# Cross-attention, then a top-two mixture-of-experts feed-forward with a shared expert

A Trainium2 kernel in raw Bass, and a series of changes to it. Each change is traced through the code, then its result is given.

The kernel normalizes the tokens, runs masked cross-attention over four batches, routes every token to two of sixteen experts, and adds a shared feed-forward and the two expert results. In the expert loop the sync engine loads gathered rows and ring weights, and the tensor engine turns the rows and runs `up(n)` and `down(n)` for 47 tiles. The scalar engine applies `Silu` in `silu_tile(n)`, and the vector engine forms the hidden product in `hidden(n)` and the scaled output in `result(n)`. GpSimd scatters the finished rows back to DRAM. The tile buffers are rings in SBUF and banks of `ps`, and only semaphore counts such as `lin_mm`, `esilu_done`, `eh_done`, `ey_mm`, `y_summed` and `yo_done` order the engines.

## The inputs

The reference program's inputs, by name, type and shape:

~~~text
x: float32 [4, 512, 128]
ctx_1024: float32 [4, 154, 128]
mask_SxS2_ik0: int32 [512, 154]
L0_xattn_Wq: float32 [128, 128]
L0_xattn_bq: float32 [128]
L0_xattn_Wk: float32 [128, 128]
L0_xattn_bk: float32 [128]
L0_xattn_Wv: float32 [128, 128]
L0_xattn_bv: float32 [128]
L0_xattn_Wo: float32 [128, 128]
L0_xattn_bo: float32 [128]
L0_ffn_Wg: float32 [128, 16]
L0_ffn_W1: float32 [16, 128, 256]
L0_ffn_b1: float32 [16, 256]
L0_ffn_W11: float32 [16, 128, 256]
L0_ffn_b11: float32 [16, 256]
L0_ffn_W2: float32 [16, 256, 128]
L0_ffn_b2: float32 [16, 128]
L0_ffn_Ws1: float32 [128, 512]
L0_ffn_bs1: float32 [512]
L0_ffn_Ws11: float32 [128, 512]
L0_ffn_bs11: float32 [512]
L0_ffn_Ws2: float32 [512, 128]
L0_ffn_bs2: float32 [128]
~~~

## The kernel

This version passes the check below. Parts that the changes do not touch are left out, as marked.

~~~python
from contextlib import ExitStack
import concourse.bass as bass
from concourse import mybir
ALU = mybir.AluOpType
ACT = mybir.ActivationFunctionType
AX = mybir.AxisListType
F32 = mybir.dt.float32
F32R = mybir.dt.float32r
BF16 = mybir.dt.bfloat16
I32 = mybir.dt.int32
U32 = mybir.dt.uint32
P = 128
B, S, D = 4, 512, 128
NH, DK = 16, 8
SK = 154
SKP = 160
NG, HG = 4, 4
NE, H = 16, 256
NX = 18
NT = B * S // P
QT = S // P
TOK = B * S
EPS = 1e-5
MASKED = -float(2 ** 100)
BIG = 1e30
TILES = 2 * TOK // P + NE
SLOTS = TILES * P
RUN = TILES - 1
GROUPS = (0, 4, 5, 1, 6, 7, 2, 8, 9, 3, 10, 11)
FILL = 8
XW = D + 2
C_ID = 0
C_MQ = 128
C_MK = 129
C_SELM = 130
C_SELO = 134
C_EPS = 138
C_DESC = 139
C_UP = 155
C_T128 = 283
C_TILE = C_T128 + NE
C_SPARE = C_TILE + TILES
C_DEST = C_SPARE + TILES
C_QUAD = C_DEST + 2 * NT
C_ROW = C_QUAD + HG
C_FIRST = C_ROW + 1
C_LAST = C_FIRST + 1
C_END = C_LAST + 32
V_BQ, V_BK, V_B1, V_B11 = 0, 4, 8, 12
V_END = 16
CW = SKP + P
WE = 2 * H + 2 * D
WB = 2 * H + 4
WU = WB + D
RP = 5
RW = 8
RH = 5
LAG = 3
RF = 8
class Chain:
    def __init__(self, eng, sem):
        self.eng, self.sem, self.base, self.i, self.per, self.k = eng, sem, 0, 0, 0, 0
    def then(self, ins):
        self.k += 1
        ins.then_inc(self.sem, 1)
        self.eng.wait_ge(self.sem, self.i * self.per + (self.base + self.k))
    def enter(self, i, per, first):
        self.base, self.i, self.per, self.k = self.base + self.k - first * per, i, per, 0
    def leave(self, end):
        assert self.k == self.per, (self.k, self.per)
        self.base, self.i, self.per, self.k = self.base + end * self.per, 0, 0, 0
def reach(eng, sem, i, per, k):
    if isinstance(i, int) and i * per + k <= 0:
        return
    eng.wait_ge(sem, i * per + k)
def first_of(i):
    return isinstance(i, int) and i == 0
def block_of(n):
    return 4 * GROUPS[n // 4] + n % 4
def rung(n):
    return sum(block_of(i) >= NE for i in range(n))
def build(nc, x, ctx_t, wq, wk, wv, wo, mask_q, mask_k, bias_cols, bv_rows, bo_rows, bs_rows, wg,
          w_shared, w_up, w_down, consts, out):
    stack = ExitStack()
    with stack:
        def sb(name, shape, dt=F32):
            return stack.enter_context(nc.sbuf_tensor(name, shape, dt))
        def sem(name):
            return stack.enter_context(nc.semaphore(name))
        slot_dram = nc.dram_tensor("slot_rows", (SLOTS, XW), F32, kind="Internal").ap()
        result_dram = nc.dram_tensor("result_rows", (SLOTS + 2 * TOK, D), F32, kind="Internal").ap()
        w_dram = nc.dram_tensor("w_biased", (NE, P, WU), F32, kind="Internal").ap()
# ... lines 93 to 119 left out
        wr = sb("wr", [P, NE, WU])
        y_b = sb("y_b", [P, 2, D])
        attention = ExitStack()
        def sa(name, shape, dt=F32):
            return attention.enter_context(nc.sbuf_tensor(name, shape, dt))
# ... lines 125 to 138 left out
        v_all = sa("v_all", [P, 2, D])
        q_part, qs = sa("q_part", [P, 2, S], F32R), sa("qs", [P, NG, S], F32R)
        setup = ExitStack()
        def ss(name, shape, dt=F32):
            return setup.enter_context(nc.sbuf_tensor(name, shape, dt))
        wq_raw, wk_raw, wv_raw = ss("wq_raw", [P, NG * P]), ss("wk_raw", [P, NG * P]), ss("wv_raw", [P, D])
        mq_raw, mk_raw = ss("mq_raw", [P, QT, SK], I32), ss("mk_raw", [P, S], I32)
        setup.close()
        pf = sa("pf", [P, RP, S])
        o_s = sa("o_s", [P, S])
        rinv = sa("rinv", [P, QT, HG])
        on = sa("on", [P, QT, D])
        attention.close()
        te = sb("te", [1, TILES], I32)
        xg = sb("xg", [P, 2, 4, XW])
        wu = sb("wu", [P, RW, WU])
        x_t = sb("x_t", [P, 2, 4 * P])
        gate, dest = sb("gate", [P, TILES]), sb("dest", [P, TILES], U32)
        e_s, e_h = sb("e_s", [P, 4, H]), sb("e_h", [P, RH, H])
        yo = sb("yo", [P, 4, D])
        xo = sb("xo", [P, NT, 2, D])
        f_s, f_h = sb("f_s", [P, 2, S]), sb("f_h", [P, RF, S])
        ps = stack.enter_context(nc.psum_tensor("ps", [P, 8, 512], F32))
        Q_, M_, KS_, ST_, O_, T_ = 0, 1, 2, 4, 6, 7
        AB_, SUM_ = 2, (0, 6)
        TX_, A_, B_, Y_ = 0, 2, 4, 6
        (ld_x, ld_c, ld_w, ld_m, ld_ctx, ld_b, zeroed, dve_step, cleared, scanned, consts_done, whi_done, ln_var, ln_std, ln_step, normed, turned_mm, turned_hi, turned_lo, lgt_mm,
         xn_done, xt_done, xhi_done, xlo_done, ctx_hi_done, ctx_split, k_mm,
         k_part_done, k_stack_done, ks_done, ksl_done, v_mm, v_done, rinv_done, vx_done, vl_done, q_mm,
         q_part_done, qs_done, smax_mm, max_done, mt_mm, qmax_done, st_mm, exp_done, pv_mm, os_done, ot_mm,
         on_done, ont_mm, ont_done, x1_mm, x1_done, w_split, lg_done, ex_in, ex_done, copied, sel_done,
         rank_mm, rank_read, slots_done, sent, tile_known, te_summed, te_mm, a_mm, b_mm, silu_done, h_done, w2_mm,
         x2_done, tx_mm, xgt_done, meta_done, gate_mm, lin_mm, esilu_done, eh_done,
         ey_mm, yo_done, out_done, stored, ld_wk, ld_wq, ld_xr, ld_cr, ld_wr, pool_cleared, bias_done, wlo_done, scaled, wk_split, biased, w_kept, y_summed, ld_d) = (sem(n) for n in (
            "ld_x ld_c ld_w ld_m ld_ctx ld_b zeroed dve_step cleared scanned "
            "consts_done whi_done ln_var ln_std ln_step normed turned_mm turned_hi turned_lo lgt_mm "
            "xn_done xt_done xhi_done xlo_done ctx_hi_done ctx_split k_mm k_part_done "
            "k_stack_done ks_done ksl_done v_mm v_done rinv_done vx_done vl_done q_mm q_part_done qs_done smax_mm "
            "max_done mt_mm qmax_done st_mm exp_done pv_mm os_done ot_mm on_done ont_mm ont_done x1_mm x1_done "
            "w_split lg_done ex_in ex_done copied sel_done rank_mm rank_read slots_done sent tile_known te_summed te_mm a_mm b_mm "
            "silu_done h_done w2_mm x2_done tx_mm xgt_done meta_done "
            "gate_mm lin_mm esilu_done eh_done ey_mm yo_done out_done stored ld_wk ld_wq ld_xr ld_cr ld_wr pool_cleared bias_done wlo_done scaled wk_split biased w_kept y_summed ld_d").split())
        ld_f = [sem(f"ld_f{par}") for par in range(2)]
        ld_g = [sem(f"ld_g{par}") for par in range(2)]
        ld_u = [sem(f"ld_u{r}") for r in range(RW)]
        ld_r = [sem(f"ld_r{c}") for c in range(B)]
        returned = [sem(f"returned{r}") for r in range(4)]
        ident = cst[:, C_ID:C_ID + P]
        def up_weights(n):
            e = block_of(n)
            return wr[:, e, :] if e < NE else wu[:, rung(n) % RW, :]
        block = stack.enter_context(nc.Block())
        @block.sync
        def _(sp):
# ... lines 193 to 212 left out
            sp.dma_start(slot_dram.rearrange("(p a s) n -> p a (s n)", p=P, s=FILL),
                         zero[:, :].unsqueeze(1).to_broadcast([P, TILES // FILL, FILL * XW])).then_inc(zeroed, 16)
            rows = slot_dram.rearrange("(g j p) n -> g p j n", p=P, j=4)
            def load_rows(g):
                if g >= 2:
                    sp.wait_ge(tx_mm, g - 1)
                    sp.wait_ge(meta_done, g - 1)
                sp.dma_start(xg[:, g % 2, :, :], rows[GROUPS[g]]).then_inc(ld_g[g % 2], 16)
            ring = [n for n in range(RUN) if block_of(n) >= NE]
            def load_weights(d):
                n = block_of(ring[d])
                e = sp.value_load(te[0:1, n:n + 1], min_val=0, max_val=NE - 1)
                if d >= RW:
                    sp.wait_ge(yo_done, ring[d - RW] + 1)
                sp.dma_start(wu[:, d % RW, :], w_dram[bass.ds(e, 1), :, :].rearrange("a p n -> (a p) n")
                             ).then_inc(ld_u[d % RW], 16)
# ... lines 229 to 237 left out
            d = RW
            for n in range(RUN):
                if n % 4 == 1 and n // 4 + 3 < TILES // 4:
                    load_rows(n // 4 + 3)
# ... lines 242 to 244 left out
            for r in range(4):
                sp.wait_ge(returned[r], (RUN - r + 3) // 4 * 16)
            pairs = result_dram[SLOTS:SLOTS + 2 * TOK, :].rearrange("(p t k) d -> p t k d", t=NT, k=2)
            for c in range(B):
# ... lines 249 to 255 left out
        def _(dve):
            chain = Chain(dve, dve_step)
            link = chain.then
            def statistics(tiles, rows):
                for t, row in zip(tiles, rows):
                    last = dve.bn_stats(bn[:, t, :], row)
                return last
            def block_statistics(c):
                tiles = range(QT * c, QT * c + QT)
                link(statistics(tiles, (xs[:, t, :] for t in tiles)))
                for t in tiles:
                    last = dve.bn_aggr(mv[:, t, :], bn[:, t, :])
                return last
            def scales(count, cols):
                dve.wait_ge(ln_std, count)
                link(dve.reciprocal(rstd[:, cols], std[:, cols]))
                dve.scalar_tensor_tensor(out=nmr[:, cols], in0=mv[:, cols, 0], scalar=-1.0, in1=rstd[:, cols],
                                         op0=ALU.mult, op1=ALU.mult).then_inc(scaled, 1)
            def norm_block(c):
                for t in range(QT):
                    last = dve.tensor_scalar(xn_b[:, t, :], xs[:, t, :], rstd[:, t:t + 1], nmr[:, t:t + 1],
                                             ALU.mult, ALU.add)
                last.then_inc(xn_done, 1)
            def batch_rows(b, nb, q):
                return xs[:, bass.ds((b + nb) * QT + q, 1), :].rearrange("p a d -> p (a d)")
            def batch_statistics(b, nb):
                reach(dve, x1_done, b, 1, nb + 1)
# ... lines 283 to 300 left out
            def batch_low(b, nb):
                reach(dve, turned_hi, b, 1, nb + 1)
                tok = bass.ds((b + nb) * S, S)
                dve.tensor_tensor(x_lo[:, tok], ps[:, T_, :], x_hi[:, tok].bitcast(F32), ALU.subtract).then_inc(turned_lo, 1)
            def four(v, b):
                return v[:, QT * b:QT * b + QT]
            def four_rows(v, b):
                return four(v, b).unsqueeze(2).to_broadcast([P, QT, NE])
            desc = cst[:, C_DESC:C_DESC + NE].unsqueeze(1).to_broadcast([P, QT, NE])
            def largest(b, of, m, one):
                tiles = slice(QT * b, QT * b + QT)
                link(dve.tensor_reduce(four(m, b), of[:, tiles, :], AX.X, ALU.max))
                link(dve.tensor_tensor(one[:, tiles, :], of[:, tiles, :], four_rows(m, b), ALU.is_equal))
            def first_of_largest(b, one):
                tiles = slice(QT * b, QT * b + QT)
                link(dve.tensor_tensor(one[:, tiles, :], one[:, tiles, :], desc, ALU.mult))
                link(dve.tensor_reduce(four(mi, b), one[:, tiles, :], AX.X, ALU.max))
                link(dve.tensor_tensor(one[:, tiles, :], four_rows(mi, b), desc, ALU.is_equal))
            def read_logits(b):
                tiles = slice(QT * b, QT * b + QT)
                dve.wait_ge(lgt_mm, b + 1)
                parts = ps[:, M_, 0:2 * QT * NE].rearrange("p (t a e) -> p t a e", a=2, e=NE)
                link(dve.tensor_copy(lg[:, tiles, :], parts[:, :, 0, :]))
                dve.tensor_tensor(lg[:, tiles, :], parts[:, :, 1, :], lg[:, tiles, :], ALU.add).then_inc(lg_done, 1)
# ... lines 325 to 347 left out
            def per_row(v):
                return v.unsqueeze(1).to_broadcast([P, QT, NE])
            def slots(b, step):
                tiles = slice(QT * b, QT * b + QT)
# ... lines 352 to 380 left out
            def next_blocks(b):
                dve.tensor_scalar(thr[:, b + 1, :], nb[:, b + 1, :], float(P), None, ALU.mult)
                link(dve.scalar_tensor_tensor(out=q_step[:, :], in0=delta[:, b, :], scalar=0.0, in1=q_jump[:, b, :],
                                              op0=ALU.is_gt, op1=ALU.mult))
                link(dve.tensor_tensor(q_last[:, b + 1, :], q_last[:, b, :], q_step[:, :], ALU.add))
            def tile_experts():
                link(dve.tensor_scalar(past[:, :, :], end[:, :, :], cst[:, C_ROW:C_ROW + 1], None, ALU.is_le))
                link(dve.tensor_reduce(te_part[:, :], past[:, :, :], AX.X, ALU.add))
                link(dve.scalar_tensor_tensor(out=te_one[:, 0:B], in0=past[:, :, NE - 1], scalar=-float(NE), in1=te_part[:, :],
                                              op0=ALU.mult, op1=ALU.add))
                dve.tensor_reduce(te_col[:, :], te_one[:, :], AX.X, ALU.add).then_inc(te_summed, 1)
            def low_block(c):
                dve.wait_ge(xhi_done, c + 1)
                dve.tensor_tensor(x_lo[:, c * S:(c + 1) * S], ps[:, T_, :],
                                  x_hi[:, c * S:(c + 1) * S].bitcast(F32), ALU.subtract).then_inc(xlo_done, 1)
            dve.memset(mpad[:, :, :, :], 0.0)
            for v, first in ((cum, 0), (nb, 1), (thr, P)):
                dve.memset(v[:, 0, :], float(first))
            dve.wait_ge(ld_x, 16)
            block_statistics(0).then_inc(ln_var, 1)
# ... lines 401 to 422 left out
            def other_lows():
                dve.wait_ge(whi_done, 4)
                for hi, lo, raw in ((wv_hi[:, :], wv_lo[:, :], wv_raw[:, :]),
                                    (wg_hl[:, 0:NE], wg_hl[:, NE:2 * NE], wg_s[:, :])):
                    last = dve.tensor_tensor(lo, raw, hi.bitcast(F32), ALU.subtract)
                last.then_inc(wlo_done, 1)
# ... lines 429 to 435 left out
            def empty_rows():
                link(dve.tensor_reduce(row_nan[:, :], mq_b[:, :, :], AX.X, ALU.max))
                link(dve.tensor_scalar(row_any[:, :], row_nan[:, :], 0.0, None, ALU.is_equal))
                link(dve.reciprocal(row_inv[:, :], row_any[:, :]))
                link(dve.tensor_tensor(row_nan[:, :], row_any[:, :], row_inv[:, :], ALU.mult))
                link(dve.tensor_scalar(row_nan[:, :], row_nan[:, :], -1.0, None, ALU.add))
            def add_bias(q):
                rows = xs[:, :, :].rearrange("p (b q) d -> p b q d", q=QT)[:, :, q, :]
                return dve.scalar_tensor_tensor(out=rows, in0=rows, scalar=row_nan[:, q:q + 1],
                                                in1=bor[:, :].unsqueeze(1).to_broadcast([P, B, D]),
                                                op0=ALU.add, op1=ALU.add)
            def key_stack(b, m):
                reach(dve, k_part_done, b, 4, m + 1)
                reach(dve, ks_done, b, 16, 4 * m - 4)
                dve.scalar_tensor_tensor(out=k_stack[:, m % 2, :], in0=ps[:, Q_, 0:SKP],
                                         scalar=vec[:, V_BK + m % 4:V_BK + m % 4 + 1], in1=k_part[:, m % 2, :].bitcast(F32),
                                         op0=ALU.add, op1=ALU.subtract).then_inc(k_stack_done, 1)
# ... lines 453 to 458 left out
            def row_max(b, m, q):
                for a in range(2):
                    reach(dve, smax_mm, b, 32, 8 * m + 2 * q + a + 1)
                    dve.tensor_reduce(mpad[:, m % 2, q, 96 + 2 * a:98 + 2 * a],
                                      ps[:, KS_ + a, 0:2 * SK].rearrange("p (c k) -> p c k", c=2),
                                      AX.X, ALU.max, negate=True).then_inc(max_done, 1)
            def normalize(b, m):
                reach(dve, ot_mm, b, 4, m + 1)
# ... lines 467 to 480 left out
            def add_attention(b, nb):
                reach(dve, x1_mm, b, 1, nb + 1)
                tiles = bass.ds((b + nb) * QT, QT)
                dve.tensor_tensor(xs[:, tiles, :], ps[:, T_, :].rearrange("p (q d) -> p q d", q=QT), xs[:, tiles, :],
                                  ALU.add).then_inc(x1_done, 1)
            def add_biases(i):
                rows = wr[:, 4 * i:4 * i + 4, WB:WB + D]
                dve.tensor_tensor(rows, rows, bsr[:, :].unsqueeze(1).to_broadcast([P, 4, D]), ALU.add).then_inc(biased, 1)
            def batch(b):
                last = b == B - 1
# ... lines 491 to 590 left out
            def add_shared(c):
                dve.wait_ge(w2_mm, 2 * c + 2)
                rows = xs[:, QT * c:QT * c + QT, :]
                dve.tensor_tensor(rows, ps[:, SUM_[c % 2], :].rearrange("p (q d) -> p q d", q=QT), rows,
                                  ALU.add).then_inc(x2_done, 1)
            def publish_tiles():
                dve.wait_ge(te_mm, 1)
                dve.tensor_copy(te[:, :], ps[0:1, M_, 0:TILES]).then_inc(tile_known, 1)
# ... lines 599 to 626 left out
            tile_experts()
            linear_half(9)
            add_shared(0)
            publish_tiles()
            for k in range(10, 16):
                linear_half(k)
                if k == 13:
                    add_shared(1)
            add_shared(2)
            add_shared(3)
            def meta(g):
                dve.wait_ge(ld_g[g % 2], 16 * (g // 2) + 16)
                cols = slice(4 * g, 4 * g + 4)
                dve.tensor_copy(gate[:, cols].unsqueeze(2), xg[:, g % 2, :, D:D + 1])
                dve.tensor_tensor(dest[:, cols].unsqueeze(2), xg[:, g % 2, :, D + 1:D + 2],
                                  cst[:, C_SPARE + 4 * g:C_SPARE + 4 * g + 4].unsqueeze(2),
                                  ALU.max).then_inc(meta_done, 1)
            def hidden(n):
                dve.wait_ge(esilu_done, 2 * n + 2)
                if n >= RH:
                    dve.wait_ge(ey_mm, n - RH + 1)
                for c in range(2):
                    cols = slice(P * c, P * c + P)
                    dve.scalar_tensor_tensor(out=e_h[:, n % RH, cols], in0=ps[:, A_ + n % 4, H + P * c:H + P * c + P],
                                             scalar=up_weights(n)[:, 2 * H + 2 + c:2 * H + 3 + c], in1=e_s[:, n % 4, cols],
                                             op0=ALU.add, op1=ALU.mult).then_inc(eh_done, 1)
            def result(n):
                dve.wait_ge(ey_mm, n + 1)
                dve.wait_ge(meta_done, n // 4 + 1)
                if n >= 4:
                    dve.wait_ge(returned[n % 4], 16 * (n // 4))
                dve.tensor_tensor(y_b[:, n % 2, :], ps[:, Y_ + n % 2, 0:D], up_weights(n)[:, WB:WB + D],
                                  ALU.add).then_inc(y_summed, 1)
                dve.wait_ge(y_summed, n + 1)
                dve.tensor_scalar(yo[:, n % 4, :], y_b[:, n % 2, :], gate[:, n:n + 1], None,
                                  ALU.mult).then_inc(yo_done, 1)
            meta(0)
            for n in range(RUN + LAG):
                if n < RUN:
                    hidden(n)
                if n >= LAG:
                    result(n - LAG)
                if n % 4 == 2 and n // 4 + 1 < TILES // 4:
                    meta(n // 4 + 1)
            for c in range(B):
                dve.wait_ge(ld_r[c], 16)
                rows = xs[:, QT * c:QT * c + QT, :]
                link(dve.tensor_tensor(rows, rows, xo[:, QT * c:QT * c + QT, 0, :], ALU.add))
                dve.tensor_tensor(rows, rows, xo[:, QT * c:QT * c + QT, 1, :], ALU.add).then_inc(out_done, 1)
        @block.gpsimd
        def _(pool):
            def key_stacks(b, m):
                reach(pool, k_stack_done, b, 4, m + 1)
                reach(pool, st_mm, b, 20, 5 * m + 5 - 20)
                for j in range(HG):
                    pool.tensor_scalar(ks[:, HG * (m % 4) + j, :], k_stack[:, m % 2, :],
                                       cst[:, C_SELM + j:C_SELM + j + 1],
                                       cst[:, C_SELO + j:C_SELO + j + 1], ALU.mult, ALU.add).then_inc(ks_done, 1)
                reach(pool, ks_done, b, 16, 4 * m + 4)
                pool.tensor_tensor(ksl[:, m % 4, :, :], ks[:, HG * (m % 4):HG * (m % 4) + HG, P:SKP].bitcast(F32),
                                   cst[:, C_LAST:C_LAST + 32].unsqueeze(1).to_broadcast([P, HG, 32]),
                                   ALU.add).then_inc(ksl_done, 1)
            def context_low(b):
                pool.wait_ge(ctx_hi_done, b + 1)
                pool.tensor_tensor(c_lo[:, :], ctx_s[:, b, :], c_hi[:, :].bitcast(F32), ALU.subtract).then_inc(ctx_split, 1)
            def values(b, m):
                reach(pool, v_done, b, 1, m // 4 + 1)
                reach(pool, pv_mm, b, 20, 5 * m + 5 - 20)
                cols = slice(32 * (m % 4), 32 * (m % 4) + 32)
                pool.tensor_copy(vx[:, HG * (m % 4):HG * (m % 4) + HG, 0:DK],
                                 v_all[:, 0, cols].rearrange("p (h d) -> p h d", d=DK)).then_inc(vx_done, 1)
                pool.tensor_tensor(vl[:, m % 4, :, 0:DK],
                                   v_all[:, 1, cols].rearrange("p (j d) -> p j d", d=DK),
                                   cst[:, C_QUAD:C_QUAD + HG].unsqueeze(2).to_broadcast([P, HG, DK]),
                                   ALU.mult).then_inc(vl_done, 1)
            def split_weights(e):
                pool.wait_ge(ld_f[e], 16)
                pool.tensor_copy(w[:, e, 0, :], w_raw[:, e, 0:2 * H]).then_inc(w_split, 1)
                pool.wait_ge(w_split, 2 * e + 1)
                pool.tensor_tensor(w[:, e, 1, :], w_raw[:, e, 0:2 * H], w[:, e, 0, :].bitcast(F32), ALU.subtract).then_inc(w_split, 1)
# ... lines 707 to 744 left out
            send(B - 1, range(2 * QT))
            for n in range(RUN):
                pool.wait_ge(yo_done, n + 1)
                pool.indirect_dma_start(out=result_dram[:, :],
                                        out_offset=bass.IndirectOffsetOnAxis(ap=dest[:, n:n + 1], axis=0),
                                        in_=yo[:, n % 4, :], in_offset=None).then_inc(returned[n % 4], 16)
        @block.scalar
        def _(act):
            def std_dev(cols):
                act.activation(std[:, cols], mv[:, cols, 1], ACT.Sqrt, bias=cst[:, C_EPS:C_EPS + 1]).then_inc(ln_std, 1)
            def batch_std(b, nb):
                reach(act, ln_var, b, 1, nb + 3)
                std_dev(slice(0, QT))
            def batch_high(b, nb):
                reach(act, turned_mm, b, 1, nb + 1)
                act.activation(x_hi[:, bass.ds((b + nb) * S, S)], ps[:, T_, :], ACT.Copy).then_inc(turned_hi, 1)
            def copy_rows(b, nb):
                for k in range(2):
                    last = act.activation(xr[k][:, bass.ds((b + nb) * QT, QT), 0:D], xn_b[:, :, :], ACT.Copy)
                last.then_inc(copied, 1)
            def gate_exp(b):
                act.wait_ge(ex_in, b + 1)
                act.activation(ex[:, QT * b:QT * b + QT], m2[:, QT * b:QT * b + QT], ACT.Exp).then_inc(ex_done, 1)
# ... lines 768 to 775 left out
            def high_block(c):
                act.wait_ge(xt_done, c + 1)
                act.activation(x_hi[:, c * S:(c + 1) * S], ps[:, T_, :], ACT.Copy).then_inc(xhi_done, 1)
# ... lines 779 to 788 left out
            def k_hi(b, m):
                reach(act, k_mm, b, 4, m + 1)
                reach(act, k_stack_done, b, 4, m - 1)
                act.activation(k_part[:, m % 2, :], ps[:, Q_, 0:SKP], ACT.Identity, bias=mbk[:, m % 4:m % 4 + 1],
                               scale=cst[:, C_MK:C_MK + 1]).then_inc(k_part_done, 1)
            def q_hi(b, m):
                reach(act, q_mm, b, 4, m + 1)
                reach(act, qs_done, b, 4, m - 1)
                act.activation(q_part[:, m % 2, :], ps[:, Q_, :], ACT.Identity, bias=mbq[:, m % 4:m % 4 + 1],
                               scale=cst[:, C_MQ:C_MQ + 1]).then_inc(q_part_done, 1)
            def q_max_rows(b, m):
                reach(act, mt_mm, b, 4, m + 1)
                act.activation(qs[96:128, m % 4, :], ps[96:128, M_, :], ACT.Copy).then_inc(qmax_done, 1)
            def exponent(b, g, t):
                n = 5 * g + t
                reach(act, st_mm, b, 20, n + 1)
                reach(act, pv_mm, b, 20, n + 1 - RP)
                act.activation(pf[:, n % RP, :], ps[:, ST_ + n % 2, :], ACT.Exp, scale=DK ** -0.5).then_inc(exp_done, 1)
            def context_high(b, nb):
                reach(act, k_mm, b, 4, 4 * nb)
                reach(act, v_mm, b, 1, nb)
                act.activation(c_hi[:, :], ctx_s[:, bass.ds(b + nb, 1), :].rearrange("p a n -> p (a n)"),
                               ACT.Copy).then_inc(ctx_hi_done, 1)
            def outputs(b, g):
                reach(act, pv_mm, b, 20, 5 * g + 5)
                reach(act, ot_mm, b, 4, g)
                act.activation(o_s[:, :], ps[:, O_, :], ACT.Copy).then_inc(os_done, 1)
            def turned_outputs(b, nb):
                reach(act, ont_mm, b, 1, nb + 1)
                reach(act, x1_mm, b, 1, nb)
                act.activation(on_t[:, :], ps[:, T_, :], ACT.Copy).then_inc(ont_done, 1)
# ... lines 820 to 875 left out
            def silu(k):
                u = k % 4
                act.wait_ge(a_mm, k + 1)
                reach(act, h_done, 0, 0, k - 1)
                act.activation(f_s[:, k % 2, :], ps[:, AB_ + 2 * (k % 2), :], ACT.Silu,
                               bias=vec[:, V_B1 + u:V_B1 + u + 1]).then_inc(silu_done, 1)
            outputs(B - 1, NG - 1)
# ... lines 883 to 885 left out
            silu(2)
            silu(3)
            batch_std(B - 1, 0)
            silu(4)
            batch_high(B - 1, 0)
            silu(5)
            copy_rows(B - 1, 0)
            silu(6)
            silu(7)
            gate_exp(B - 1)
            for k in range(8, 16):
                silu(k)
            def x_group(g):
                act.wait_ge(tx_mm, g + 1)
                if g >= 2:
                    act.wait_ge(lin_mm, 4 * (g - 1))
                act.activation(x_t[:, g % 2, :], ps[:, TX_ + g % 2, :], ACT.Copy).then_inc(xgt_done, 1)
            def silu_tile(n):
                act.wait_ge(lin_mm, n + 1)
                if n >= 4:
                    act.wait_ge(eh_done, 2 * (n - 4) + 2)
                for c in range(2):
                    cols = slice(P * c, P * c + P)
                    act.activation(e_s[:, n % 4, cols], ps[:, A_ + n % 4, cols], ACT.Silu,
                                   bias=up_weights(n)[:, 2 * H + c:2 * H + c + 1]).then_inc(esilu_done, 1)
            x_group(0)
            for n in range(RUN):
                silu_tile(n)
                if n % 4 == 1 and n // 4 + 1 < TILES // 4:
                    x_group(n // 4 + 1)
        @block.tensor
        def _(pe):
            def split_mm(out_ap, w_hi_ap, w_lo_ap, m_hi_ap, m_lo_ap, start=True, stop=True):
                pe.matmul(out_ap, w_hi_ap, m_hi_ap, start=start, stop=False)
                pe.matmul(out_ap, w_hi_ap, m_lo_ap, start=False, stop=False)
                return pe.matmul(out_ap, w_lo_ap, m_hi_ap, start=False, stop=stop)
            def turn_block(c):
                pe.wait_ge(xn_done, c + 1)
                if c >= 2:
                    pe.wait_ge(on_done, c - 1)
                for q in range(QT):
                    last = pe.transpose(ps[:, T_, P * q:P * q + P], xn_b[:, q, :], ident)
                last.then_inc(xt_done, 1)
            def keep_clock(count):
                for i in range(count):
                    pe.matmul(ps[:, ST_, 0:P], zero[:, 0:P], zero[:, P:2 * P], start=True, stop=True)
            pe.wait_ge(pool_cleared, 1)
            keep_clock(14)
            pe.wait_ge(ld_c, 32)
            def keys(b, m):
                reach(pe, ctx_split, b, 1, m // 4 + 1)
                reach(pe, qs_done, b, 4, m)
                w = slice(P * (m % 4), P * (m % 4) + P)
                split_mm(ps[:, Q_, 0:SKP], wk_hi[:, w], wk_lo[:, w], c_hi[:, 0:SKP], c_lo[:, 0:SKP]).then_inc(k_mm, 1)
# ... lines 940 to 952 left out
            def score_rows(b, m, q):
                reach(pe, qs_done, b, 4, m + 1)
                reach(pe, ks_done, b, 16, 4 * m + 4)
                for a in range(2):
                    reach(pe, max_done, b, 32, 8 * m + 2 * q + a - 1)
                    o = ps[:, KS_ + a, 0:2 * SK].rearrange("p (c k) -> p c k", c=2)
                    h = HG * (m % 4) + 2 * a
                    pe.matmul(o, identb[:, :], mq_b[:, q:q + 1, :].to_broadcast([P, 2, SK]), start=True, stop=False)
                    pe.matmul(o, qs[0:96, m % 4, P * q:P * q + P], ks[0:96, h:h + 2, 0:SK],
                              start=False, stop=True).then_inc(smax_mm, 1)
            def turn_max(b, m):
                reach(pe, max_done, b, 32, 8 * m + 8)
# ... lines 965 to 973 left out
            def scores(b, m, t):
# ... lines 975 to 981 left out
                else:
                    pe.matmul(o, identb[:, :], mk_b[:, :], start=True, stop=False)
                    lhs = ks[:, HG * g + t - 1, 0:P]
                pe.matmul(o, lhs, qs[:, g, :], start=t == 0, stop=True).then_inc(st_mm, 1)
            def weighted(b, m, t):
                n, g = 5 * m + t, m % 4
                reach(pe, exp_done, b, 20, 5 * m + (1, 5, 5, 5, 5)[t])
                if t == 0:
                    reach(pe, os_done, b, 4, m)
                    reach(pe, vx_done, b, 4, m + 1)
                    reach(pe, vl_done, b, 4, m + 1)
                    last = pe.matmul(ps[:, O_, :], vl[:, g, :, :], pf[:, n % RP, :], start=True, stop=False,
                                     skip_group_check=True)
                else:
                    j = t - 1
                    last = pe.matmul(ps[32 * j:32 * j + 32, O_, :], vx[:, HG * g + j, :], pf[:, n % RP, :],
                                     start=False, stop=True, skip_group_check=True)
                last.then_inc(pv_mm, 1)
            def turn_out(b, m):
# ... lines 1001 to 1018 left out
            def logits(b, nb):
# ... lines 1020 to 1022 left out
                for q in range(QT):
                    tok = bass.ds((b + nb) * S + P * q, P)
                    o = ps[:, M_, 2 * NE * q:2 * NE * q + 2 * NE]
                    pe.matmul(o, x_hi[:, tok], wg_hl[:, :], start=True, stop=False, skip_group_check=True)
                    last = pe.matmul(o[:, 0:NE], x_lo[:, tok], wg_hl[:, 0:NE], start=False, stop=True,
                                     skip_group_check=True)
                last.then_inc(lgt_mm, 1)
            def rank_rows(b):
                pe.wait_ge(sel_done, b + 1)
                picks = sel[:, QT * b:QT * b + QT, :]
                for t in range(QT):
                    pe.matmul(ps[:, M_, QT * NE:QT * NE + NE], one_b[:, :], picks[:, t, :], start=t == 0,
                              stop=t == QT - 1, skip_group_check=True)
                pe.matmul(ps[:, M_, 0:QT * NE], up_b[:, :], picks.rearrange("p t e -> p (t e)"), start=True, stop=True,
                          skip_group_check=True)
                for t in range(QT - 1):
                    n = QT - 1 - t
                    last = pe.matmul(ps[:, M_, NE * (t + 1):QT * NE].rearrange("p (a e) -> p a e", e=NE), one_b[:, :],
                                     picks[:, t:t + 1, :].to_broadcast([P, n, NE]), start=False, stop=True,
                                     skip_group_check=True)
                last.then_inc(rank_mm, 1)
            def turn_batch(b, nb):
                reach(pe, on_done, b, 4, 4 * nb + 4)
                for q in range(QT):
                    last = pe.transpose(ps[:, T_, P * q:P * q + P], on[:, q, :], ident)
                last.then_inc(ont_mm, 1)
            def project(b, nb):
                reach(pe, ont_done, b, 1, nb + 1)
                for q in range(QT):
                    last = pe.matmul(ps[:, T_, P * q:P * q + P], on_t[:, P * q:P * q + P], wo_s[:, :],
                                     start=True, stop=True)
                last.then_inc(x1_mm, 1)
            def batch(b):
# ... lines 1056 to 1121 left out
            for b in range(B):
                batch(b)
            def first(k):
                reach(pe, silu_done, 0, 0, k - 1)
                reach(pe, h_done, 0, 0, k - 1)
                e, u, tok = k % 4 // 2, k % 2, slice(k // 4 * S, k // 4 * S + S)
                for m, done in ((0, a_mm), (1, b_mm)):
                    cols = slice(H * m + P * u, H * m + P * u + P)
                    split_mm(ps[:, AB_ + 2 * (k % 2) + m, :], w[:, e, 0, cols], w[:, e, 1, cols], x_hi[:, tok],
                             x_lo[:, tok]).then_inc(done, 1)
            def second(c, tiles):
# ... lines 1133 to 1141 left out
            def tile_row():
                pe.wait_ge(te_summed, 1)
                pe.matmul(ps[:, M_, 0:TILES], te_col[:, :].to_broadcast([P, P]), ident[:, 0:TILES], start=True,
                          stop=True).then_inc(te_mm, 1)
            pe.wait_ge(w_split, 4)
            first(0)
            turn_out(B - 1, NG - 1)
            first(1)
            turn_batch(B - 1, 0)
            project(B - 1, 0)
            first(2)
            first(3)
            first(4)
            first(5)
            turn_normed(B - 1, 0)
            second(0, (0, 1))
            logits(B - 1, 0)
            second(0, (2, 3))
            first(6)
            first(7)
            rank_rows(B - 1)
            first(8)
            second(1, (0, 1))
            second(1, (2, 3))
            first(9)
            first(10)
            tile_row()
            first(11)
            second(2, (0, 1))
            second(2, (2, 3))
            for k in range(12, 16):
                first(k)
            second(3, (0, 1))
            second(3, (2, 3))
            def expert_of(n):
                i = block_of(n)
                return pe.value_load(te[0:1, i:i + 1], min_val=0, max_val=NE - 1) if i >= NE else i
            def turn_rows(g):
                pe.wait_ge(ld_g[g % 2], 16 + 16 * (g // 2))
                if g >= 2:
                    pe.wait_ge(xgt_done, g - 1)
                for j in range(4):
                    last = pe.transpose(ps[:, TX_ + g % 2, P * j:P * j + P], xg[:, g % 2, j, 0:D], ident)
                last.then_inc(tx_mm, 1)
            def up(n):
                g = n // 4
                weights, d = up_weights(n), rung(n)
                if block_of(n) >= NE:
                    pe.wait_ge(ld_u[d % RW], 16 * (d // RW) + 16)
                pe.wait_ge(xgt_done, g + 1)
                rows = x_t[:, g % 2, P * (n % 4):P * (n % 4) + P]
                if n >= 4:
                    pe.wait_ge(eh_done, 2 * (n - 3))
                for c in range(2):
                    last = pe.matmul(ps[:, A_ + n % 4, P * c:P * c + P], weights[:, P * c:P * c + P], rows,
                                     start=True, stop=True)
                for c in range(2):
                    last = pe.matmul(ps[:, A_ + n % 4, H + P * c:H + P * c + P], weights[:, H + P * c:H + P * c + P], rows,
                                     start=True, stop=True)
                last.then_inc(lin_mm, 1)
            def down(n, e):
                pe.wait_ge(eh_done, 2 * n + 2)
                if n >= 2:
                    pe.wait_ge(y_summed, n - 1)
                o = ps[:, Y_ + n % 2, 0:D]
                for c in range(2):
                    last = pe.matmul(o, e_h[:, n % RH, P * c:P * c + P],
                                     wd[:, bass.ds(e, 1), D * c:D * c + D].rearrange("p a n -> p (a n)"),
                                     start=c == 0, stop=c == 1)
                last.then_inc(ey_mm, 1)
            pe.wait_ge(x2_done, B - 1)
            turn_rows(0)
            pe.wait_ge(x2_done, B)
            pe.wait_ge(tile_known, 1)
            pe.wait_ge(ld_d, 32)
            experts = {0: expert_of(0)}
            for n in range(RUN + LAG):
                if n % 4 == 1 and n // 4 + 1 < TILES // 4:
                    turn_rows(n // 4 + 1)
                if n < RUN:
                    up(n)
                if 1 <= n < RUN:
                    experts[n] = expert_of(n)
                if n >= LAG:
                    down(n - LAG, experts.pop(n - LAG))
def constants():
    import numpy as np
    c = np.zeros((P, C_END), np.float32)
    p = np.arange(P)
    c[:, C_ID:C_ID + P] = np.eye(P)
    c[:, C_MQ] = p // 32 == 1
    c[:, C_MK] = p // 32 == 2
    for j in range(HG):
        c[:, C_SELM + j] = (p < 96) & ((p % 32) // DK == j)
        c[:, C_SELO + j] = p == 96 + j
    c[:, C_EPS] = EPS
    for j in range(HG):
        c[:, C_QUAD + j] = p // 32 == j
    c[:, C_DESC:C_DESC + NE] = NE - np.arange(NE)
    c[:, C_UP:C_UP + P] = p[:, None] < p[None, :]
    e = np.arange(NE)
    c[:, C_T128:C_T128 + NE] = np.where(e > 0, P * e, -1)
    c[0:NE, C_FIRST] = e
    for i in range(32):
        c[96 + HG + min(i, SK - P), C_LAST + i] = 1
    c[:, C_TILE:C_TILE + TILES] = np.arange(TILES)
    c[:, C_SPARE:C_SPARE + TILES] = P * np.arange(TILES) + p[:, None]
    for k in range(2):
        c[:, C_DEST + NT * k:C_DEST + NT * k + NT] = SLOTS + 2 * (NT * p[:, None] + np.arange(NT)) + k
    c[:, C_ROW] = p
    return c
def kernel(x, ctx_1024, mask_SxS2_ik0, L0_xattn_Wq, L0_xattn_bq, L0_xattn_Wk, L0_xattn_bk, L0_xattn_Wv, L0_xattn_bv,
           L0_xattn_Wo, L0_xattn_bo, L0_ffn_Wg, L0_ffn_W1, L0_ffn_b1, L0_ffn_W11, L0_ffn_b11, L0_ffn_W2, L0_ffn_b2,
# ... lines 1255 to 1258 left out
    def stacked(w):
        return np.tile(np.asarray(w).T.reshape(D, NG, 1, 32), (1, 1, 4, 1)).reshape(D, NG * P)
    def stacked_bias(v):
        return np.tile(np.asarray(v).reshape(NG, 1, 32), (1, 4, 1)).reshape(NG, P).T
    def halves(w):
        return np.stack([w[..., 0:H], w[..., H:2 * H]])
    ctx_t = np.zeros((D, B, CW), np.float32)
    c = np.asarray(ctx_1024).transpose(2, 0, 1)
# ... lines 1267 to 1271 left out
    def chunks(w):
        return np.asarray(w).reshape(-1, 2, P, D).transpose(0, 2, 1, 3).reshape(-1, P, 2 * D)
    b1, b11 = (halves(v).reshape(4, P).T for v in (L0_ffn_bs1, L0_ffn_bs11))
    biases = np.concatenate([np.asarray(v).reshape(NE, 2, P) for v in (L0_ffn_b1, L0_ffn_b11)], axis=1).transpose(0, 2, 1)
    b2 = np.tile(np.asarray(L0_ffn_b2).reshape(NE, 1, D), (1, P, 1))
    arrays = {
# ... lines 1278 to 1286 left out
        "bv_rows": np.tile(np.asarray(L0_xattn_bv), (P, 1)),
        "bo_rows": np.tile(np.asarray(L0_xattn_bo), (P, 1)),
        "bs_rows": np.tile(np.asarray(L0_ffn_bs2), (P, 1)),
# ... lines 1290 to 1297 left out
    aps = [nc.dram_tensor(name, a.shape, mybir.dt.from_np(a.dtype), kind="ExternalInput").ap()
           for name, a in arrays.items()]
    out = nc.dram_tensor("out", (P, NT, D), F32, kind="ExternalOutput").ap()
    build(nc, *aps, out)
    r = run_bass_kernel_spmd(nc, [arrays], core_ids=[0])
    return r.results[0]["out"].transpose(1, 0, 2).reshape(B, S, D)
~~~

## The check

Each version is built for the chip and then run in the instruction-level simulator with its race detector on. The run must end, and the outputs must be finite and agree with the reference within bounds. A version can fail by a data race (a PSUM bank conflict among them), a semaphore race, a deadlock, NaN or inf, wrong values, a read of memory that it has not written, or a refusal by the build. The simulator fills memory that was never written with NaN and refuses most reads of bytes that still belong to an earlier tile.

## Change 1, to the kernel above

~~~diff
--- before.py
+++ after.py
@@ -661,11 +661,11 @@
                 dve.tensor_scalar(yo[:, n % 4, :], y_b[:, n % 2, :], gate[:, n:n + 1], None,
                                   ALU.mult).then_inc(yo_done, 1)
             meta(0)
-            for n in range(RUN + LAG):
+            for n in range(RUN + 2):
                 if n < RUN:
                     hidden(n)
-                if n >= LAG:
-                    result(n - LAG)
+                if n >= 2:
+                    result(n - 2)
                 if n % 4 == 2 and n // 4 + 1 < TILES // 4:
                     meta(n // 4 + 1)
             for c in range(B):
~~~

The change makes the vector engine's expert loop run `result` two iterations behind `hidden` instead of `LAG`, while the tensor engine's loop keeps `down` at `LAG`. Two things are to be checked: whether `result(n - 2)`, waiting on `ey_mm`, closes no cycle of waits with `up(n + 1)` and `down(n - 2)`, and whether `meta_done` reaches the count that `result` awaits at the shorter distance.

`result(n - 2)` waits for `ey_mm` at `n - 1`, which `down(n - 2)` raises. The tensor engine issues `down(n - 2)` in its trip `n + 1`, behind `up(n + 1)`. That `up` needs `eh_done` at `2 * (n - 2)`, an `xgt_done` count that the scalar engine raises ahead of `silu_tile(n)`, and a ring weight slot last used by tile `n - 7` or an older one. `down(n - 2)` needs `eh_done` at `2 * n - 2` and `y_summed` at `n - 3`.

When the vector engine reaches `result(n - 2)`, it has issued `hidden(n)` and `result(n - 3)`. These bring `eh_done` to `2 * n + 2` and `y_summed` to `n - 2`. All the counts come from work ahead of the waiting instruction, so no circle closes.

`meta(0)` stands before the loop, and `meta(g)` is issued in trip `4 * g - 2`. The first tile that needs `meta_done` at `g + 1` is `4 * g`, whose `result` now runs in trip `4 * g + 2`, four trips later. `load_rows(g)` itself waits only for `tx_mm` and `meta_done` at `g - 1`. The last trip, 48, runs `result(46)`, so all 47 tiles are finished.

Verdict: it passes the check.

Result: the version passed the check.

## Change 2, to the kernel above

~~~diff
--- before.py
+++ after.py
@@ -1202,7 +1202,7 @@
             def down(n, e):
                 pe.wait_ge(eh_done, 2 * n + 2)
                 if n >= 2:
-                    pe.wait_ge(y_summed, n - 1)
+                    pe.wait_ge(yo_done, n - 1)
                 o = ps[:, Y_ + n % 2, 0:D]
                 for c in range(2):
                     last = pe.matmul(o, e_h[:, n % RH, P * c:P * c + P],
~~~

The change makes `down(n)` wait for `yo_done` instead of `y_summed` at the same count, `n - 1`. Two things are to be checked: whether `yo_done` at `n - 1` implies that `result(n - 2)` has finished reading its `Y_` bank of `ps`, and whether the waits on `returned` and `meta_done` ahead of `yo_done` are met without needing `down(n)`.

`result(n - 2)` reads bank `Y_ + n % 2` in its `dve.tensor_tensor`, which raises `y_summed`. Then come a wait for `y_summed` at `n - 1` and the `dve.tensor_scalar` that raises `yo_done`. Each tile adds one to either count. `yo_done` can reach `n - 1` only when the `tensor_scalar` of tile `n - 2` or a later one has run, and each of these stands behind a wait for `y_summed` at `n - 1` or more. The bank has therefore been read before `down(n)` writes it.

The waits on `meta_done` and `returned` stand ahead of both vector instructions, so `y_summed` lay behind them already. For tile `n - 2`, `returned[(n - 2) % 4]` needs the scatter of tile `n - 6`, which GpSimd issues at `yo_done` of `n - 5`. `meta(g)` is issued in trip `4 * g - 2`, ahead of `result(4 * g)` in trip `4 * g + 3`. `result(n - 2)` itself follows `hidden(n + 1)`, which needs `up(n + 1)` and `down(n - 4)`. The tensor engine issues both before `down(n)` in trip `n + 3`, so none of these waits needs `down(n)`.

Verdict: it passes the check.

Result: the version passed the check.

## Change 3, on top of change 2

~~~diff
--- before.py
+++ after.py
@@ -162,6 +162,12 @@
         Q_, M_, KS_, ST_, O_, T_ = 0, 1, 2, 4, 6, 7
         AB_, SUM_ = 2, (0, 6)
         TX_, A_, B_, Y_ = 0, 2, 4, 6
+        def hidden_half(bank, n, c):
+            first = H * (n // 2 % 2) + P * c
+            return ps[:, bank + n % 2, first:first + P]
+        def result_half(n):
+            first = D * (n // 2 % 2)
+            return ps[:, Y_ + n % 2, first:first + D]
         (ld_x, ld_c, ld_w, ld_m, ld_ctx, ld_b, zeroed, dve_step, cleared, scanned, consts_done, whi_done, ln_var, ln_std, ln_step, normed, turned_mm, turned_hi, turned_lo, lgt_mm,
          xn_done, xt_done, xhi_done, xlo_done, ctx_hi_done, ctx_split, k_mm,
          k_part_done, k_stack_done, ks_done, ksl_done, v_mm, v_done, rinv_done, vx_done, vl_done, q_mm,
@@ -642,12 +648,13 @@
                                   cst[:, C_SPARE + 4 * g:C_SPARE + 4 * g + 4].unsqueeze(2),
                                   ALU.max).then_inc(meta_done, 1)
             def hidden(n):
-                dve.wait_ge(esilu_done, 2 * n + 2)
+                dve.wait_ge(lin_mm, n + 1)
                 if n >= RH:
                     dve.wait_ge(ey_mm, n - RH + 1)
                 for c in range(2):
+                    dve.wait_ge(esilu_done, 2 * n + c + 1)
                     cols = slice(P * c, P * c + P)
-                    dve.scalar_tensor_tensor(out=e_h[:, n % RH, cols], in0=ps[:, A_ + n % 4, H + P * c:H + P * c + P],
+                    dve.scalar_tensor_tensor(out=e_h[:, n % RH, cols], in0=hidden_half(B_, n, c),
                                              scalar=up_weights(n)[:, 2 * H + 2 + c:2 * H + 3 + c], in1=e_s[:, n % 4, cols],
                                              op0=ALU.add, op1=ALU.mult).then_inc(eh_done, 1)
             def result(n):
@@ -655,7 +662,7 @@
                 dve.wait_ge(meta_done, n // 4 + 1)
                 if n >= 4:
                     dve.wait_ge(returned[n % 4], 16 * (n // 4))
-                dve.tensor_tensor(y_b[:, n % 2, :], ps[:, Y_ + n % 2, 0:D], up_weights(n)[:, WB:WB + D],
+                dve.tensor_tensor(y_b[:, n % 2, :], result_half(n), up_weights(n)[:, WB:WB + D],
                                   ALU.add).then_inc(y_summed, 1)
                 dve.wait_ge(y_summed, n + 1)
                 dve.tensor_scalar(yo[:, n % 4, :], y_b[:, n % 2, :], gate[:, n:n + 1], None,
@@ -901,12 +908,12 @@
                     act.wait_ge(lin_mm, 4 * (g - 1))
                 act.activation(x_t[:, g % 2, :], ps[:, TX_ + g % 2, :], ACT.Copy).then_inc(xgt_done, 1)
             def silu_tile(n):
-                act.wait_ge(lin_mm, n + 1)
-                if n >= 4:
-                    act.wait_ge(eh_done, 2 * (n - 4) + 2)
+                act.wait_ge(gate_mm, n + 1)
                 for c in range(2):
+                    if n >= 4:
+                        act.wait_ge(eh_done, 2 * (n - 4) + c + 1)
                     cols = slice(P * c, P * c + P)
-                    act.activation(e_s[:, n % 4, cols], ps[:, A_ + n % 4, cols], ACT.Silu,
+                    act.activation(e_s[:, n % 4, cols], hidden_half(A_, n, c), ACT.Silu,
                                    bias=up_weights(n)[:, 2 * H + c:2 * H + c + 1]).then_inc(esilu_done, 1)
             x_group(0)
             for n in range(RUN):
@@ -1191,19 +1198,22 @@
                 pe.wait_ge(xgt_done, g + 1)
                 rows = x_t[:, g % 2, P * (n % 4):P * (n % 4) + P]
                 if n >= 4:
+                    pe.wait_ge(esilu_done, 2 * (n - 3))
+                for c in range(2):
+                    last = pe.matmul(hidden_half(A_, n, c), weights[:, P * c:P * c + P], rows,
+                                     start=True, stop=True)
+                last.then_inc(gate_mm, 1)
+                if n >= 4:
                     pe.wait_ge(eh_done, 2 * (n - 3))
                 for c in range(2):
-                    last = pe.matmul(ps[:, A_ + n % 4, P * c:P * c + P], weights[:, P * c:P * c + P], rows,
-                                     start=True, stop=True)
-                for c in range(2):
-                    last = pe.matmul(ps[:, A_ + n % 4, H + P * c:H + P * c + P], weights[:, H + P * c:H + P * c + P], rows,
+                    last = pe.matmul(hidden_half(B_, n, c), weights[:, H + P * c:H + P * c + P], rows,
                                      start=True, stop=True)
                 last.then_inc(lin_mm, 1)
             def down(n, e):
                 pe.wait_ge(eh_done, 2 * n + 2)
-                if n >= 2:
-                    pe.wait_ge(yo_done, n - 1)
-                o = ps[:, Y_ + n % 2, 0:D]
+                if n >= 4:
+                    pe.wait_ge(y_summed, n - 3)
+                o = result_half(n)
                 for c in range(2):
                     last = pe.matmul(o, e_h[:, n % RH, P * c:P * c + P],
                                      wd[:, bass.ds(e, 1), D * c:D * c + D].rearrange("p a n -> p (a n)"),
~~~

The change places tiles `n` and `n + 2` in two halves of shared banks through `hidden_half` and `result_half`, and splits the gate and linear waits with `gate_mm`. Two things are to be checked: whether the tensor engine never writes a bank while another engine reads its other half, and whether `esilu_done`, `eh_done` and `y_summed` release each half only after tile `n - 4` is read.

`hidden_half(A_, n, c)` gives bank `2 + n % 2` at column `H * (n // 2 % 2) + P * c`. Tile 0 uses columns 0 to 255 of bank 2, and tile 2 uses columns 256 to 511 of the same bank. `silu_tile(0)` starts reading at `gate_mm` of 1. `up(2)` skips its `esilu_done` wait because `n >= 4` is false, and tiles 0 to 3 use resident weights, so its only wait is for `xgt_done` at 1.

The tensor engine can therefore write the upper half of bank 2 while the scalar engine reads the lower half, with no semaphore between them. The Trainium skill, "PSUM — Partial Sum Buffer", states that a different address in the same bank and quadrant still collides.

For the halves alone the counts suffice: `esilu_done` and `eh_done` at `2 * (n - 3)` and `y_summed` at `n - 3` each cover tile `n - 4`. None covers tile `n - 2`, which shares the bank. Banks 4 to 7 have the same hole, but `hidden(0)` and `result(0)` come after `silu_tile(0)`, so bank 2 is met first.

Verdict: it fails with a data race.

Result: the version failed with a data race.

~~~text
PsumBankConflict: PSUM bank conflict (core 0): Activation READ(ps) and the earlier PE WRITE(ps) both use PSUM bank 2, partitions 0-31, and nothing orders them: the earlier instruction is PE instruction #1058 and engine Activation is only synchronized with PE instructions through #1046. Two engines may not access one 2048-byte PSUM bank within the same 32-partition quadrant at the same time, reads included and whether or not their bytes overlap (here partitions 0-127 on PE and 0-127 on Activation): the bank is one single-ported RAM per partition and the hardware does not arbitrate. On trn2 the NEFF runs to completion and NRT reports TRAINIUM_NC_ERROR_TYPE_PSUM_COLLISION (NRT_EXEC_COMPLETED_WITH_ERR, code 1004), a colliding read can return corrupted data and a colliding Activation or DVE write is mostly dropped; measured for every pairing of a PE write, an Activation read or write and a DVE read or write in one block, clean across quadrants and across banks. Order the two with a semaphore wait, or put them on different banks. (neuron-cc's scheduler fences such pairs, in a pass concourse does not run; Tile serializes the accesses to each PSUM bank.)
[cut]
~~~

## Change 4, on top of change 1

This one passes the check and is taken as given; a later change starts from it.

~~~diff
--- before.py
+++ after.py
@@ -54,8 +54,7 @@
 WU = WB + D
 RP = 5
 RW = 8
-RH = 5
-LAG = 3
+RH = 3
 RF = 8
 class Chain:
     def __init__(self, eng, sem):
@@ -642,13 +641,14 @@
                                   cst[:, C_SPARE + 4 * g:C_SPARE + 4 * g + 4].unsqueeze(2),
                                   ALU.max).then_inc(meta_done, 1)
             def hidden(n):
-                dve.wait_ge(esilu_done, 2 * n + 2)
+                dve.wait_ge(lin_mm, n + 1)
                 if n >= RH:
                     dve.wait_ge(ey_mm, n - RH + 1)
                 for c in range(2):
+                    dve.wait_ge(esilu_done, 2 * n + c + 1)
                     cols = slice(P * c, P * c + P)
-                    dve.scalar_tensor_tensor(out=e_h[:, n % RH, cols], in0=ps[:, A_ + n % 4, H + P * c:H + P * c + P],
-                                             scalar=up_weights(n)[:, 2 * H + 2 + c:2 * H + 3 + c], in1=e_s[:, n % 4, cols],
+                    dve.scalar_tensor_tensor(out=e_h[:, n % RH, cols], in0=ps[:, B_ + n % 2, cols],
+                                             scalar=up_weights(n)[:, 2 * H + 2 + c:2 * H + 3 + c], in1=e_s[:, n % 2, cols],
                                              op0=ALU.add, op1=ALU.mult).then_inc(eh_done, 1)
             def result(n):
                 dve.wait_ge(ey_mm, n + 1)
@@ -901,12 +901,12 @@
                     act.wait_ge(lin_mm, 4 * (g - 1))
                 act.activation(x_t[:, g % 2, :], ps[:, TX_ + g % 2, :], ACT.Copy).then_inc(xgt_done, 1)
             def silu_tile(n):
-                act.wait_ge(lin_mm, n + 1)
-                if n >= 4:
-                    act.wait_ge(eh_done, 2 * (n - 4) + 2)
+                act.wait_ge(gate_mm, n + 1)
                 for c in range(2):
+                    if n >= 2:
+                        act.wait_ge(eh_done, 2 * (n - 2) + c + 1)
                     cols = slice(P * c, P * c + P)
-                    act.activation(e_s[:, n % 4, cols], ps[:, A_ + n % 4, cols], ACT.Silu,
+                    act.activation(e_s[:, n % 2, cols], ps[:, A_ + n % 2, cols], ACT.Silu,
                                    bias=up_weights(n)[:, 2 * H + c:2 * H + c + 1]).then_inc(esilu_done, 1)
             x_group(0)
             for n in range(RUN):
@@ -1190,19 +1190,22 @@
                     pe.wait_ge(ld_u[d % RW], 16 * (d // RW) + 16)
                 pe.wait_ge(xgt_done, g + 1)
                 rows = x_t[:, g % 2, P * (n % 4):P * (n % 4) + P]
-                if n >= 4:
-                    pe.wait_ge(eh_done, 2 * (n - 3))
+                if n >= 2:
+                    pe.wait_ge(esilu_done, 2 * (n - 1))
                 for c in range(2):
-                    last = pe.matmul(ps[:, A_ + n % 4, P * c:P * c + P], weights[:, P * c:P * c + P], rows,
+                    last = pe.matmul(ps[:, A_ + n % 2, P * c:P * c + P], weights[:, P * c:P * c + P], rows,
                                      start=True, stop=True)
+                last.then_inc(gate_mm, 1)
+                if n >= 2:
+                    pe.wait_ge(eh_done, 2 * (n - 1))
                 for c in range(2):
-                    last = pe.matmul(ps[:, A_ + n % 4, H + P * c:H + P * c + P], weights[:, H + P * c:H + P * c + P], rows,
+                    last = pe.matmul(ps[:, B_ + n % 2, P * c:P * c + P], weights[:, H + P * c:H + P * c + P], rows,
                                      start=True, stop=True)
                 last.then_inc(lin_mm, 1)
             def down(n, e):
                 pe.wait_ge(eh_done, 2 * n + 2)
                 if n >= 2:
-                    pe.wait_ge(y_summed, n - 1)
+                    pe.wait_ge(yo_done, n - 1)
                 o = ps[:, Y_ + n % 2, 0:D]
                 for c in range(2):
                     last = pe.matmul(o, e_h[:, n % RH, P * c:P * c + P],
@@ -1215,15 +1218,15 @@
             pe.wait_ge(tile_known, 1)
             pe.wait_ge(ld_d, 32)
             experts = {0: expert_of(0)}
-            for n in range(RUN + LAG):
+            for n in range(RUN + 2):
                 if n % 4 == 1 and n // 4 + 1 < TILES // 4:
                     turn_rows(n // 4 + 1)
                 if n < RUN:
                     up(n)
                 if 1 <= n < RUN:
                     experts[n] = expert_of(n)
-                if n >= LAG:
-                    down(n - LAG, experts.pop(n - LAG))
+                if n >= 2:
+                    down(n - 2, experts.pop(n - 2))
 def constants():
     import numpy as np
     c = np.zeros((P, C_END), np.float32)
~~~

## Change 5, to the kernel above

~~~diff
--- before.py
+++ after.py
@@ -642,7 +642,7 @@
                                   cst[:, C_SPARE + 4 * g:C_SPARE + 4 * g + 4].unsqueeze(2),
                                   ALU.max).then_inc(meta_done, 1)
             def hidden(n):
-                dve.wait_ge(esilu_done, 2 * n + 2)
+                dve.wait_ge(lin_mm, n + 1)
                 if n >= RH:
                     dve.wait_ge(ey_mm, n - RH + 1)
                 for c in range(2):
~~~

The change replaces the wait on `esilu_done` at the head of `hidden` by a wait on `lin_mm` at `n + 1`. Two things are to be checked: whether `silu_tile(n)` has written `e_s[:, n % 4, cols]` before `hidden(n)` reads it, and whether `eh_done` at `2 * (n - 3)` implies that `silu_tile(n - 4)` has read its bank before `up(n)` overwrites it.

`silu_tile(n)` waits for `lin_mm` at `n + 1`, reads bank `A_ + n % 4` and writes `e_s[:, n % 4, cols]`. `hidden(n)` takes that slot as `in1`, and now waits for the same `lin_mm` count. When `up(0)` raises `lin_mm` to 1, the scalar and vector engines are released together. For tile 0 no other wait applies, as `n >= RH` is false. `hidden(0)` can read slot 0 of `e_s` before the first `Silu` has written it. `e_s` is allocated after `attention.close()`, in space that the attention buffers gave up, so on a chip the product would use stale data.

`eh_done` at `2 * (n - 3)` used to stand behind `esilu_done`, hence behind the scalar engine's reads of tile `n - 4`. It now shows only that the vector engine has finished, so `up(6)` can overwrite bank 4 under `silu_tile(2)`. `silu_tile(0)` and `hidden(0)` can also read bank 2 side by side. The first of these needs tile 6 and the other needs two reads; the empty slot is met by the first read of `hidden(0)`.

Verdict: it reads memory that it has not written, or goes out of bounds.

Result: the version read memory that it had not written, or went out of bounds.

~~~text
RuntimeError: Attempt to read data for sbuf tensor e_s (id: 106) accessed memory that's potentially conflicting with
  - k_part (line 124, 
~~~

## Change 6, on top of change 4

~~~diff
--- before.py
+++ after.py
@@ -153,7 +153,7 @@
         wu = sb("wu", [P, RW, WU])
         x_t = sb("x_t", [P, 2, 4 * P])
         gate, dest = sb("gate", [P, TILES]), sb("dest", [P, TILES], U32)
-        e_s, e_h = sb("e_s", [P, 4, H]), sb("e_h", [P, RH, H])
+        e_s, e_h = sb("e_s", [P, 2, H]), sb("e_h", [P, RH, H])
         yo = sb("yo", [P, 4, D])
         xo = sb("xo", [P, NT, 2, D])
         f_s, f_h = sb("f_s", [P, 2, S]), sb("f_h", [P, RF, S])
@@ -641,7 +641,7 @@
                                   cst[:, C_SPARE + 4 * g:C_SPARE + 4 * g + 4].unsqueeze(2),
                                   ALU.max).then_inc(meta_done, 1)
             def hidden(n):
-                dve.wait_ge(lin_mm, n + 1)
+                dve.wait_ge(esilu_done, 2 * n + 2)
                 if n >= RH:
                     dve.wait_ge(ey_mm, n - RH + 1)
                 for c in range(2):
~~~

The change allocates `e_s` with two slots instead of four and makes `hidden` begin with a wait on `esilu_done` instead of `lin_mm`. Two things are to be checked: whether the linear matmuls of `up(n)` into `ps[:, B_ + n % 2]` have completed before `hidden(n)` reads them, and whether the buffers allocated after `e_s` overlap at their new addresses no attention buffer still in use.

`up(n)` issues two gate matmuls into bank `A_ + n % 2`, raises `gate_mm`, and then issues two linear matmuls into bank `B_ + n % 2`, the second of which raises `lin_mm`. `silu_tile(n)` waits for `gate_mm` at `n + 1`. So `esilu_done` at `2 * n + 2` shows that the gate matmuls have completed, and nothing about the linear ones.

The changed `hidden(n)` has no wait on `lin_mm`. For tile 0 its first instruction reads columns 0 to 127 of bank 4, while the linear matmul of `up(0)` into columns 128 to 255 of bank 4 is ordered against it by no semaphore. The Trainium skill, "PSUM — Partial Sum Buffer", counts a tensor-engine write and a vector read in one bank and quadrant as a collision, at disjoint columns too. That the `Silu` takes time is not an order.

`e_s` is indexed by `n % 2` everywhere, so two slots hold it. The smaller allocation moves `e_h`, `yo`, `xo`, `f_s` and `f_h` by 2 * 256 * 4 = 2,048 bytes per partition. It touches no bank of `ps` and no wait, so the hole at bank 4 stands wherever they land.

Verdict: it fails with a data race.

Result: the version failed with a data race.

~~~text
PsumBankConflict: PSUM bank conflict (core 0): DVE READ(ps) and the earlier PE WRITE(ps) both use PSUM bank 4, partitions 0-31, and nothing orders them: the earlier instruction is PE instruction #1048 and engine DVE is only synchronized with PE instructions through #1046. Two engines may not access one 2048-byte PSUM bank within the same 32-partition quadrant at the same time, reads included and whether or not their bytes overlap (here partitions 0-127 on PE and 0-127 on DVE): the bank is one single-ported RAM per partition and the hardware does not arbitrate. On trn2 the NEFF runs to completion and NRT reports TRAINIUM_NC_ERROR_TYPE_PSUM_COLLISION (NRT_EXEC_COMPLETED_WITH_ERR, code 1004), a colliding read can return corrupted data and a colliding Activation or DVE write is mostly dropped; measured for every pairing of a PE write, an Activation read or write and a DVE read or write in one block, clean across quadrants and across banks. Order the two with a semaphore wait, or put them on different banks. (neuron-cc's scheduler fences such pairs, in a pass concourse does not run; Tile serializes the accesses to each PSUM bank.)
[cut]
~~~
